# A change to a kernel

A Trainium2 kernel in raw Bass. Each change is traced through the code before it is run; then its result is given, and at the end why.

## The inputs

The reference program's inputs, by name, type and shape:

~~~text
x: float32 [16, 128, 256]
ctx_2048: float32 [16, 128, 256]
mask_BxSxS2_ff0: float32 [16, 128, 128]
g_xattn: float32 [4]
g_ffn: float32 [4]
L0_xattn_Wq: float32 [512, 256]
L0_xattn_Wk: float32 [256, 64]
L0_xattn_Wv: float32 [256, 64]
L0_xattn_Wsk: float32 [256, 64]
L0_xattn_Wsv: float32 [256, 64]
L0_xattn_Wo: float32 [256, 256]
L0_ffn_router_w: float32 [8, 256]
L0_ffn_w1: float32 [8, 256, 128]
L0_ffn_w2: float32 [8, 256, 128]
L0_ffn_w3: float32 [8, 128, 256]
L1_xattn_gamma: float32 []
L1_ffn_gate_w: float32 [8, 256]
L1_ffn_expert_w: float32 [8, 256, 256]
L1_ffn_expert_b: float32 [8, 256]
L2_xattn_wq: float32 [256, 256]
L2_xattn_bq: float32 [256]
L2_xattn_wk: float32 [256, 256]
L2_xattn_bk: float32 [256]
L2_xattn_wv: float32 [256, 256]
L2_xattn_bv: float32 [256]
L2_xattn_wo: float32 [256, 256]
L2_xattn_bo: float32 [256]
L2_ffn_factors: float32 [8, 256, 256]
L2_ffn_bias: float32 [256]
L3_ffn_w12: float32 [8, 256, 256]
L3_ffn_w3: float32 [8, 256, 128]
L3_ffn_router_w: float32 [8, 256]
L3_ffn_expert_bias: float32 [8]
L3_ffn_sw1: float32 [1024, 256]
L3_ffn_sw2: float32 [1024, 256]
L3_ffn_sw3: float32 [256, 1024]
~~~

## The kernel

This version passes the check below. Parts that the changes do not touch are left out, as marked.

~~~python
import numpy as np
from contextlib import ExitStack
import concourse.bass as bass
from concourse import mybir
F32 = mybir.dt.float32
BF16 = mybir.dt.bfloat16
F32R = mybir.dt.float32r
U32 = mybir.dt.uint32
ALU = mybir.AluOpType
ACT = mybir.ActivationFunctionType
AX = mybir.AxisListType
NB = 16
T = 128
C = 256
NC = C // 128
# ... lines 16 to 19 left out
NQB = T // QB
# ... lines 21 to 23 left out
KEYS_T = [64, 64, 128, 128]
KEYS_Q = [(0, 32), (0, 64), (0, 96), (32, 96)]
FILLS_Q = [(0, 0, 4), (1, 0, 4), (2, 0, 2), (2, 2, 2), (3, 0, 2), (3, 2, 2)]
FILLS_T = [(0, 2), (1, 2), (2, 0), (2, 1), (3, 0), (3, 1)]
TOP_E = 8
class Flag:
    def __init__(self, sem, per, credit=0, base=0):
        self.sem, self.per, self.credit = sem, per, base + credit
        self.given = credit
    def at(self, item, k):
        return item * self.per + (k + self.credit)
def bass_program(nc, a, out, n_stages=8):
    ctx = ExitStack()
    with ctx:
        def sb(name, shape, dt=F32):
            return ctx.enter_context(nc.sbuf_tensor(name, shape, dt))
        def sem(name):
            return ctx.enter_context(nc.semaphore(name))
        def flag(name, per, credit=0):
            return Flag(sem(name), per, credit)
        psum = ctx.enter_context(nc.psum_tensor("psum", [128, 8 * 512], F32))
        def bank(n, k=1):
            return psum[:, 512 * n:512 * (n + k)]
        x = sb("x", [128, NB, C])
# ... lines 48 to 54 stand in the diff
        stats = sb("stats", [128, 4, 6])
        mv = sb("mv", [128, 4, 2])
        veps = sb("veps", [128, 4, 1])
# ... lines 58 to 60 left out
        xnT = sb("xnT", [128, 2, NC, 2 * T])
        zero_ready = sem("zero_ready")
        waited = sem("waited")
        w_attn = sb("w_attn", [128, 2560])
        w0x = w_attn[:, 0:768].rearrange("p (c n) -> p c n", c=NC)
        w0c = w_attn[:, 768:1536].rearrange("p (c n) -> p c n", c=NC)
        w0o = w_attn[0:64, 1536:2560].rearrange("p (g n) -> p g n", g=G0)
        ext0 = sb("ext0", [128, HK0 * sum(2 * k for k in KEYS_T)], BF16)
        mxq0 = sb("mxq0", [128, 128], BF16)
        ohq0 = sb("ohq0", [128, 128], BF16)
        ctxT = sb("ctxT", [128, 2, NC, T])
# ... lines 72 to 81 left out
        PT = sb("PT", [128, 12 * 512])
        rden = sb("rden", [128, 512])
        bc_sb = sb("bc_sb", [128, 512])
        sel0 = sb("sel0", [128, 64])
# ... lines 86 to 89 left out
        v0 = arena[:, 10240:14080].rearrange("p (s c w) -> p s c w", s=2, c=3)
        w1a = arena[:, 0:4096].rearrange("p (e c v m) -> p e c v m", e=TOP_E, c=NC, v=2)
        w1b = arena[:, 4096:6144].rearrange("p (e n) -> p e n", e=TOP_E)
        w3e = arena[:, 6144:10240].rearrange("p (c n) -> p c n", c=NC)
        w7a = arena[:, 0:8192].rearrange("p (e c v m) -> p e c v m", e=16, c=NC, v=2)
# ... lines 95 to 100 stand in the diff
        staging = PT[:, 0:4096]
        half = sb("half", [128, 2, 9])
        lg = sb("lg", [128, 2, TOP_E])
        sg8 = sb("sg8", [128, 2, TOP_E])
        sel8 = sb("sel8", [128, 2, TOP_E])
# ... lines 106 to 109 left out
        th = sb("th", [128, 2, 8])
# ... lines 111 to 124 left out
        sel2s = sb("sel2s", [68, 128])
        v2_ready = sem("v2_ready")
        sel2 = sb("sel2", [96, 8, 128], BF16)
# ... lines 128 to 138 left out
        bkc = sb("bkc", [128, 4])
        rows4 = sb("rows4", [128, 5, C])
        qwT = sb("qwT", [128, 2, NC, C], BF16)
        qw = sb("qw", [128, 2, 2, C], BF16)
        wsc = sb("wsc", [128, 4, 2, 2])
        diag = staging[:, 1024:1536].rearrange("p (n m) -> p n m", n=4)
        onesf = sb("onesf", [128, 128])
        qsc = sb("qsc", [128, 2, 4])
        qt_f = sb("qt_f", [128, C])
# ... lines 148 to 154 left out
        v4_ready = sem("v4_ready")
# ... lines 156 to 161 left out
        fsum = kv_f[:].rearrange("p s c k -> p (s c k)").rearrange("p (c n) -> p c n", c=NC)
        fb = sb("fb", [128, C])
        gs5 = sb("gs5", [128, 1])
        qo = sb("qo", [128, C], BF16)
        qoT = sb("qoT", [128, NC, T], BF16)
        with nc.sbuf_tensor("q_parts", [128, 2, H0, R0], BF16) as q_parts:
# ... lines 168 to 176 stand in the diff
        w_loaded = [sem(f"w_loaded{k}") for k in range(8)]
        prep_w = Flag(sem("prep_w"), 0)
        f = {}
        shared = {}
        def stage_flags(s, names, n_items=NB):
            for n, per, credit in names:
                count = NB // 2 if n[-1] in "01" else NB if (n, per, credit) in LN else n_items
# ... lines 184 to 189 left out
        def give(eng, keys):
            for key in keys:
                fl = f.get(key)
                if fl and fl.given and (key[1], fl.given) not in given:
                    given.add((key[1], fl.given))
                    eng.sem_inc(fl.sem, fl.given)
# ... lines 196 to 226 left out
        ends[0] = (x_done.sem, NB)
        for s in (1, 3, 5, 7):
            fl = f[s, "acc"]
            ends[s] = (fl.sem, fl.at(NB // 2, 0))
        for n, s in enumerate((2, 4, 6)):
            ends[s] = (x_done.sem, NB * (n + 2))
        block = ctx.enter_context(nc.Block())
        def items(eng, front, back, n=NB, unroll=2):
# ... lines 235 to 237 left out
                    back(i * unroll + u, u % 2, lambda v=u: front(i * unroll + (v + 1), (v + 1) % 2, i + (v + 1) // 2))
            for b in range(n - unroll, n):
                nxt = (lambda v=b: front(v + 1, (v + 1) % 2, (v + 1) // 2)) if b + 1 < n else (lambda: None)
# ... lines 241 to 252 stand in the diff
                    load(i * 2 + (u + 2), u)
        def ln_stats(s, dve, b, slot, i4):
            F = lambda n: f[s, n]
# ... lines 256 to 259 left out
        def ln_apply(s, dve, b, i4, out_):
            F = lambda n: f[s, n]
            dve.wait_ge(F("rstd").sem, F("rstd").at(b, 1))
            nc.vector.tensor_scalar(out_, x[:, b], mv[:, i4, 0:1], rstd[:, i4], ALU.subtract, ALU.mult).then_inc(F("xn").sem, 1)
        def rstd_step(st, pool):
            F = lambda n: f[st, n]
            def rs(b, s):
                pool.wait_ge(F("mv").sem, F("mv").at(b, 1))
                plain(pool)
                nc.gpsimd.tensor_scalar(veps[:, s], mv[:, s, 1:2], EPS_LN, None, ALU.add).then_inc(F("veps").sem, 1)
# ... lines 270 to 278 left out
        def split3(V, eng, src, dst, res, fl, item, k0=0):
            if V is nc.gpsimd:
                plain(eng)
            V.tensor_copy(dst(0), src).then_inc(fl.sem, 1)
            eng.wait_ge(fl.sem, fl.at(item, k0 + 1))
            V.tensor_tensor(res, src, dst(0), ALU.subtract).then_inc(fl.sem, 1)
            eng.wait_ge(fl.sem, fl.at(item, k0 + 2))
            if V is nc.gpsimd:
                plain(eng)
            V.tensor_copy(dst(1), res).then_inc(fl.sem, 1)
            eng.wait_ge(fl.sem, fl.at(item, k0 + 3))
            V.tensor_tensor(dst(2), res, dst(1), ALU.subtract).then_inc(fl.sem, 1)
# ... lines 291 to 301 left out
        def s0_dve(dve):
# ... lines 303 to 306 left out
            def split(b, s):
                P = F("parts")
# ... lines 309 to 312 left out
                V.tensor_copy(qp(0, 3), qv.unsqueeze(2).to_broadcast([128, H0, 3, D0])).then_inc(P.sem, 1)
# ... lines 314 to 316 left out
                V.tensor_copy(kp(0), kf).then_inc(P.sem, 1)
                V.tensor_copy(kp(1), kf)
                V.tensor_copy(kp(5), kf)
                dve.wait_ge(P.sem, P.at(b, 1))
                V.tensor_tensor(rv, qv, qp(0, 1).rearrange("p h o d -> p h (o d)"), ALU.subtract).then_inc(P.sem, 1)
                dve.wait_ge(P.sem, P.at(b, 2))
                V.tensor_tensor(kr, kf, kp(0), ALU.subtract).then_inc(P.sem, 1)
                dve.wait_ge(P.sem, P.at(b, 3))
                V.tensor_copy(qp(1, 2), rv.unsqueeze(2).to_broadcast([128, H0, 2, D0])).then_inc(P.sem, 1)
                dve.wait_ge(P.sem, P.at(b, 4))
                V.tensor_copy(kp(2), kr)
                V.tensor_copy(kp(3), kr).then_inc(P.sem, 1)
                dve.wait_ge(P.sem, P.at(b, 5))
                V.tensor_tensor(qp(5, 1).rearrange("p h o d -> p h (o d)"), rv, qp(1, 1).rearrange("p h o d -> p h (o d)"), ALU.subtract)
                dve.wait_ge(P.sem, P.at(b, 6))
                V.tensor_tensor(kp(4), kr, kp(3), ALU.subtract).then_inc(P.sem, 1)
# ... lines 333 to 336 left out
                V.tensor_copy(vv[:, 0:2], kvv).then_inc(P.sem, 1)
            def finish(p):
                wait("pv", p, 1)
                V.reciprocal(rden[64:72], bank(3)[64:72]).then_inc(F("rden").sem, 1)
# ... lines 341 to 343 left out
                V.tensor_tensor(oT0[:].rearrange("p g (b q) -> p b g q", b=NQB), bank(3)[0:64].rearrange("p (b g q) -> p b g q", b=NQB, g=G0),
                                bc_sb[0:64].rearrange("p (b g q) -> p b g q", b=NQB, g=G0), ALU.mult).then_inc(F("oT").sem, 1)
            def update(p):
                wait("y", p, 1)
                V.scalar_tensor_tensor(x[:, p], bank(2)[:, 0:C], gates[:, 0:1], x[:, p], ALU.mult, ALU.add).then_inc(x_done.sem, 1)
            def first():
# ... lines 350 to 355 stand in the diff
                for k, (qb, j, m) in enumerate(FILLS_Q):
                    w = 2 * KEYS_Q[qb][1]
                    wait("sq", b, k + 1)
                    src = bank(4 + 2 * (k % 2), 2).rearrange("p (e c) -> p e c", e=2)[:, :, 0:m * w].rearrange("p e (j w) -> p e j w", w=w)
                    V.tensor_reduce(mx0[:, qb, j:j + m].rearrange("p j e -> p e j"), src, axis=AX.X, op=ALU.max, negate=True).then_inc(F("mx").sem, 1)
                wait("mx", b, 6)
                split3(V, dve, mx0[:].rearrange("p q j e -> p (q j e)"), lambda r: mxp0[:, r], mxr0[:], F("mparts"), b)
# ... lines 363 to 365 left out
                V.tensor_copy(mxq0[0:96, :], bank(2).bitcast(BF16)[0:96, 0:128]).then_inc(F("mxT").sem, 1)
# ... lines 367 to 375 left out
        def s0_act(act):
# ... lines 377 to 380 left out
            def copy_xnT(b, s):
                wait("xnT_psum", b, 1)
                A.copy(xnT[:, s, :, 0:T], bank(0)[:, 0:C].rearrange("p (c t) -> p c t", c=NC)).then_inc(F("xnT").sem, 1)
# ... lines 384 to 390 left out
            def body(p, b, n, s, turn, turn_b):
                wait("kT_psum", b, 1)
                A.copy(kT0[:], bank(1).bitcast(BF16).rearrange("p (j c t) -> p j c t", j=4, c=2)).then_inc(F("qkT").sem, 1)
                for k in range(2):
                    wait("qT_psum", b, k + 1)
                    src = bank(1 + (k + 1) % 2).bitcast(BF16).rearrange("p (j g b q) -> p j b g q", j=2, g=G0, b=NQB)
                    A.copy(qT0[:, 2 * k], src[:, 0])
                    A.copy(qT0[:, 2 * k + 1], src[:, 1]).then_inc(F("qkT").sem, 1)
# ... lines 399 to 407 left out
        def s0_pe(pe):
# ... lines 409 to 454 left out
            def body(p, b, n, s, turn, turn_b):
                if p is not None:
                    values(p, 1 - s, (0, 1))
                P = F("parts")
# ... lines 459 to 477 left out
                for k, (qb, j0, m) in enumerate(FILLS_Q):
                    k0, w = KEYS_Q[qb]
# ... lines 480 to 500 left out
                nc.tensor.transpose(bank(2).bitcast(BF16)[0:96, 0:128], mxp0[:].rearrange("p a r -> p (a r)"), identb[:]).then_inc(F("mxT_psum").sem, 1)
# ... lines 502 to 520 left out
                    t.then_inc(F("st").sem, 1)
# ... lines 522 to 535 left out
                output(p)
            pipeline(pe, first, body, last)
# ... lines 538 to 543 stand in the diff
            for u in range(2):
                ln_apply(st, dve, 2 * p + u, 2 * s + u, xn[:, s, u])
        def ff_front_pe(st, pe, p, s):
            F = lambda n: f[st, n]
            pe.wait_ge(F("xn").sem, F("xn").at(2 * p + 1, 1))
            for c in range(NC):
# ... lines 550 to 552 left out
        def ff_front_act(st, act, p, s):
            F = lambda n: f[st, n]
            act.wait_ge(F("xnT_psum").sem, F("xnT_psum").at(p, 1))
            nc.scalar.copy(xnT[:, s], bank(0).rearrange("p (c t) -> p c t", c=NC)).then_inc(F("xnT").sem, 1)
# ... lines 557 to 567 left out
        def router_dve(st, dve, p):
# ... lines 569 to 576 left out
            def settle(back=0):
                dve.wait_ge(R.sem, R.at(p, k[0] - back))
            dve.wait_ge(F("lg_psum").sem, F("lg_psum").at(p, 1))
            V.tensor_copy(lg[:], bank(1)[:, 0:16].rearrange("p (u e) -> p u e", u=2)).then_inc(F("lg").sem, 1)
            src = lg
            dve.wait_ge(F("lg").sem, F("lg").at(p, 1))
            if st == 7:
# ... lines 584 to 588 left out
                src = sel8
# ... lines 590 to 633 left out
        def glu_pe(st, pe):
            F = lambda n: f[st, n]
            MM = nc.tensor.matmul
            wa, wb, n = (w1a, w1b, 8) if st == 1 else (w7a, w7b, 16)
            def front(p, s, turn):
                ff_front_pe(st, pe, p, s)
            def back(p, s, nxt):
                router_pe(st, pe, p, s)
                for j in range(n + 1):
                    if j < n:
                        pe.wait_ge(F("h").sem, F("h").at(p, j - 1))
                        for v in range(2):
                            for c in range(NC):
                                t = MM(bank(2 + j % 2)[:, 256 * v:256 * (v + 1)], wa[:, j, c, v], xnT[:, s, c], start=(c == 0), stop=(c == NC - 1))
                        t.then_inc(F("up").sem, 1)
                    if j == n // 2:
                        nxt()
                    if j > 0:
                        i = j - 1
                        pe.wait_ge(F("h").sem, F("h").at(p, i + 1))
                        if i < 8:
                            pe.wait_ge(F("acc").sem, F("acc").at(p, i - 1 if (st == 1 or i >= 2) else -1))
                        elif i == 8:
                            pe.wait_ge(F("acc").sem, F("acc").at(p, 0))
                        for u in range(2):
                            o = bank(4 + i % 2 if i < 8 else 6)[:, C * u:C * (u + 1)]
                            if i < 8:
                                t = MM(o, hT[:, i % 2, T * u:T * (u + 1)], wb[:, i], start=True, stop=True)
                            else:
                                t = MM(o, hT[:, i % 2, T * u:T * (u + 1)], wb[:, i], start=(i == 8 and u == 0), stop=(i == n - 1), skip_group_check=True)
                        t.then_inc(F("y").sem, 1)
            items(pe, front, back, n=NB // 2)
# ... lines 666 to 680 left out
        def glu_dve(st, dve):
# ... lines 682 to 686 left out
            def back(p, s, nxt):
# ... lines 688 to 693 left out
                for j in range(n + 1):
                    if j < n:
                        dve.wait_ge(F("silu").sem, F("silu").at(p, j + 1))
                        dve.wait_ge(F("y").sem, F("y").at(p, j - 1))
                        V.tensor_tensor(hT[:, j % 2], sil[:, j % 2], bank(2 + j % 2)[:, 256:512], ALU.mult).then_inc(F("h").sem, 1)
                    if 0 < j <= 8:
                        i = j - 1
                        dve.wait_ge(F("y").sem, F("y").at(p, i + 1))
                        if i > 0:
                            dve.wait_ge(acc.sem, acc.at(p, i))
# ... lines 704 to 709 stand in the diff
                    V.scalar_tensor_tensor(x[:, bass.ds(2 * p, 2)], bank(6).rearrange("p (u c) -> p u c", u=2), gates[:, 7:8], x[:, bass.ds(2 * p, 2)],
                                           ALU.mult, ALU.add).then_inc(acc.sem, 1)
            items(dve, front, back, n=NB // 2)
        def s3_pe(pe):
            F = lambda n: f[3, n]
            MM = nc.tensor.matmul
            def front(p, s, turn):
                ff_front_pe(3, pe, p, s)
            def back(p, s, nxt):
                router_pe(3, pe, p, s)
                for j in range(4):
                    if j == 2:
                        nxt()
                    pe.wait_ge(F("acc").sem, F("acc").at(p, 4 * j - 4))
                    for u in range(2):
                        o = bank(2 + 2 * (j % 2) + u)
                        for c in range(NC):
                            MM(o, xnT[:, s, c, T * u:T * (u + 1)], w3e[:, c, 512 * j:512 * (j + 1)], start=(c == 0), stop=False)
                        t = MM(o, ones96[:], ebias[:, 512 * j:512 * (j + 1)], start=False, stop=True)
                    t.then_inc(F("y").sem, 1)
            items(pe, front, back, n=NB // 2)
# ... lines 731 to 737 left out
        def s3_dve(dve):
# ... lines 739 to 741 left out
            def back(p, s, nxt):
# ... lines 743 to 745 left out
                for j in range(4):
                    dve.wait_ge(F("y").sem, F("y").at(p, j + 1))
                    for e in range(2):
                        for u in range(2):
# ... lines 750 to 752 left out
                            nc.vector.scalar_tensor_tensor(x[:, 2 * p + u], bank(2 + 2 * (j % 2) + u)[:, C * e:C * (e + 1)], cw[:, u, 2 * j + e:2 * j + e + 1],
                                                           x[:, 2 * p + u], ALU.mult, ALU.add).then_inc(acc.sem, 1)
# ... lines 755 to 774 left out
        def s5_dve(dve):
# ... lines 776 to 779 left out
            def back(p, s, nxt):
                nxt()
                xs = x[:, bass.ds(2 * p, 2)]
                V.tensor_tensor(xs, xs, fb[:].unsqueeze(1).to_broadcast([128, 2, C]), ALU.add).then_inc(F("bias").sem, 1)
                dve.wait_ge(F("bias").sem, F("bias").at(p, 1))
                dve.wait_ge(F("y").sem, F("y").at(p, 1))
                V.scalar_tensor_tensor(xs, bank(2 + s).rearrange("p (u c) -> p u c", u=2), gs5[:], xs, ALU.mult, ALU.add).then_inc(F("acc").sem, 1)
            items(dve, front, back, n=NB // 2)
        POS_Q, POS_K = (0, 1, 0, 1, 0, 2), (0, 0, 1, 1, 2, 0)
        def s2_sp(sp):
# ... lines 790 to 802 left out
            for u in range(2):
                sp.wait_ge(c_out[u], 16 * (NB // 2))
# ... lines 805 to 810 stand in the diff
            with sp.Fori(0, NB // 2 - 1) as i:
                for u in range(2):
                    b, n = i * 2 + u, i * 2 + (u + 2)
                    store_q(n, u, i + 1)
                    sp.wait_ge(F("st").sem, F("st").at(b, 4))
# ... lines 816 to 819 left out
        def s2_pool(pool):
            F = lambda n: f[2, n]
            P = nc.gpsimd
            rs = rstd_step(2, pool)
            def lay(b, s, turn, wait=True):
# ... lines 825 to 831 left out
                P.tensor_copy(v2b[:, s, :, 64:640].rearrange("p l (h w) -> p l h w", h=4)[:, :, :, 0:16], raw[:, :, 4:8]).then_inc(F("v").sem, 1)
            P.memset(tail, 0.0).then_inc(v2_ready, 1)
            P.memset(rd2[:], 0.0).then_inc(v2_ready, 1)
# ... lines 835 to 852 left out
        def s2_dve(dve):
# ... lines 854 to 857 left out
            def operands(b, s):
                ln_apply(2, dve, b, s, xn[:, s, 0])
                P = F("parts")
# ... lines 861 to 868 left out
                V.scalar_tensor_tensor(q_tmp[64:128], bank(3)[64:128, C:2 * C], gg[64:128], bc_sb[64:128, 0:C], ALU.mult, ALU.mult).then_inc(F("on").sem, 1)
# ... lines 870 to 875 left out
            def body(p, b, n, s, turn, turn_b):
                if n is not None:
                    ln_stats(2, dve, n, None, s)
                for k in range(4):
                    wait("sq", b, k + 1)
                    V.tensor_reduce(mx2[:, k // 2, 4 * (k % 2):4 * (k % 2) + 4], bank(4 + 2 * (k % 2), 2).rearrange("p (h l) -> p h l", h=4),
                                    axis=AX.X, op=ALU.max, negate=True).then_inc(F("mx").sem, 1)
# ... lines 883 to 901 left out
                    act.wait_ge(F("st").sem, F("st").at(b, k + 1))
                    nc.scalar.activation(PT[:, 1024 * k:1024 * (k + 1)], bank(4 + 2 * (k % 2), 2), ACT.Exp, scale=0.25).then_inc(F("p").sem, 1)
            pipeline(act, lambda: act.wait_ge(v2_ready, 2), body, lambda p, s: sums(p), ahead=2)
        def s2_pe(pe):
# ... lines 906 to 922 left out
            def spread(p):
                wait("rden", p, 1)
                MM(bank(2)[:, 0:C], sel2s[0:68], rd2[:], start=True, stop=True).then_inc(F("bc_psum").sem, 1)
            def body(p, b, n, s, turn, turn_b):
# ... lines 927 to 949 left out
                for k in range(4):
# ... lines 951 to 954 left out
                    for j in range(2):
                        h = 2 * k + j
                        for lt in range(2):
                            o = bank(4 + 2 * (k % 2) + j)[:, 256 * lt:256 * (lt + 1)]
                            MM(o, sel2[:, h], mxq2[:], start=True, stop=False)
                            t = MM(o, kop[:, s, h, 128 * lt:128 * (lt + 1)], qop[:, s, h], start=False, stop=True)
                    t.then_inc(F("st").sem, 1)
            def last(p, s):
# ... lines 963 to 1021 stand in the diff
                sp.dma_start(ctxT[:, s], a["ctxT"][:, b]).then_inc(F(f"ctx_loaded{s}").sem, 16)
                sp.dma_start(msk[:, s, 0], a["mask"][:, b]).then_inc(F(f"msk_loaded{s}").sem, 16)
                sp.dma_start(msk[:, s, 1], a["maskT"][:, b]).then_inc(F(f"msk_loaded{s}").sem, 16)
            load(0, 0)
            load(1, 1)
            with sp.Fori(0, NB // 2 - 1) as i:
# ... lines 1028 to 1032 left out
        def s4_pool(pool):
            F = lambda n: f[4, n]
            P = nc.gpsimd
            rs = rstd_step(4, pool)
            def split(b, s, turn, wait=True):
# ... lines 1038 to 1040 left out
                    pool.wait_ge(F("st").sem, F("st").at(b, -2))
                    plain(pool)
                P.tensor_copy(mskp[:, s, :, 0], msk[:, s]).then_inc(F("msk").sem, 1)
                pool.wait_ge(F("msk").sem, F("msk").at(b, 1))
                P.tensor_tensor(mskp[:, s, :, 1], msk[:, s], mskp[:, s, :, 0].bitcast(F32), ALU.subtract).then_inc(F("msk").sem, 1)
# ... lines 1046 to 1053 left out
        def s4_dve(dve):
# ... lines 1055 to 1062 left out
            def scale(b, s):
                wait("q_psum", b, 1)
                D = F("qdve")
                V.scalar_tensor_tensor(q_tmp[:], bank(1)[:, 0:C], qsc[:, s, 1:2], rows4[:, 3], ALU.mult, ALU.mult).then_inc(D.sem, 1)
# ... lines 1067 to 1081 left out
                t.then_inc(F("on").sem, 1)
# ... lines 1083 to 1160 left out
        def s4_pe(pe):
# ... lines 1162 to 1220 left out
            def body(p, b, n, s, turn, turn_b):
# ... lines 1222 to 1237 left out
                nc.tensor.transpose(bank(2).bitcast(BF16)[0:48, 0:128], mxp4[:].rearrange("p r h -> p (r h)"), identb[:]).then_inc(F("mxT_psum").sem, 1)
# ... lines 1239 to 1249 left out
                    t.then_inc(F("st").sem, 1)
# ... lines 1251 to 1268 left out
        def s6_sp(sp):
            F = lambda n: f[6, n]
            def load(b, s):
                sp.dma_start(ctxT[:, s], a["ctxT"][:, b]).then_inc(F(f"ctx_loaded{s}").sem, 16)
# ... lines 1273 to 1278 stand in the diff
                    load(i * 2 + (u + 2), u)
        sgm = PT[:, 0:1024].rearrange("p (s n m) -> p s n m", s=2, n=2)
        def s6_dve(dve):
# ... lines 1282 to 1285 left out
            def back(b, s, nxt):
                nxt()
                dve.wait_ge(F("y").sem, F("y").at(b, 1))
                nc.vector.scalar_tensor_tensor(x[:, b], bank(4 + s)[:, 0:C], gates[:, 3:4], x[:, b], ALU.mult, ALU.add).then_inc(x_done.sem, 1)
# ... lines 1290 to 1298 left out
        def s6_pe(pe):
            F = lambda n: f[6, n]
            MM = nc.tensor.matmul
            def front(b, s, turn):
                pe.wait_ge(F("xn").sem, F("xn").at(b, 1))
                pe.wait_ge(F(f"ctx_loaded{s}").sem, F(f"ctx_loaded{s}").at(turn, 32))
# ... lines 1305 to 1307 left out
            def back(b, s, nxt):
                nxt()
                pe.wait_ge(F("s").sem, F("s").at(b, 1))
                pe.wait_ge(x_done.sem, b + (3 * NB - 1))
# ... lines 1312 to 1316 left out
        c_parts = Flag(sem("c_parts"), 4)
        c_out = [sem("c_out0"), sem("c_out1")]
        def ctx_pipeline(pool, fetch):
# ... lines 1320 to 1333 left out
            with pool.Fori(1, NB // 2 - 1) as i:
                for u in range(2):
                    one(i * 2 + u, u, i, False, False)
            for u in range(2):
# ... lines 1338 to 1364 stand in the diff
            sp.dma_start(out, x[:]).then_inc(done, 16)
# ... lines 1366 to 1382 stand in the diff
            give(act, [(0, "p")])
            s0_act(act)
            for s, prog in enumerate((None, lambda: glu_act(1, act), lambda: s2_act(act), lambda: s3_act(act), lambda: s4_act(act),
# ... lines 1386 to 1448 stand in the diff
                s6_dve(dve)
            if n_stages > 7:
                stage_over(dve, 7)
# ... lines 1452 to 1458 stand in the diff
                fetch(0, 0)
                fetch(1, 1)
                ctx_pipeline(pool, fetch)
            for s in range(1 if n_stages > 2 else 0, n_stages):
                stage_over(pool, s)
                if s == 2:
# ... lines 1465 to 1470 stand in the diff
                    nc.gpsimd.memset(v4, 0.0).then_inc(v4_ready, 1)
                    pool.wait_ge(v4_ready, 1)
                    for g in range(4):
                        t = nc.gpsimd.memset(v4[:, :, :, 69 * g + 64:69 * g + 65], 1.0)
                    t.then_inc(v4_ready, 1)
# ... lines 1476 to 1498 stand in the diff
        return ((u + 0x7FFF + ((u >> 16) & 1)) >> 16).astype(np.uint16)
    def back(bits):
        return (bits.astype(np.uint32) << 16).view(np.float32)
    def chunks(w):
        return np.ascontiguousarray(w.reshape(NC, 128, -1).transpose(1, 0, 2))
    d = {}
    d["x"] = np.ascontiguousarray(inp["x"].transpose(1, 0, 2))
# ... lines 1506 to 1542 left out
    def units(gate, value, down):
        up = np.stack([gate, value], 2).reshape(-1, NC, 128, 2, 128).transpose(2, 0, 1, 3, 4)
        return up.reshape(128, -1), down.transpose(1, 0, 2).reshape(128, -1)
    up, down = units(inp["L0_ffn_w1"], inp["L0_ffn_w2"], inp["L0_ffn_w3"])
    d["w13"] = np.ascontiguousarray(np.concatenate([up, down, chunks(inp["L1_ffn_expert_w"].transpose(2, 0, 1).reshape(C, -1)).reshape(128, -1)], 1))
    w12 = inp["L3_ffn_w12"].transpose(0, 2, 1)
    s1, s2 = (inp[n].reshape(8, 128, C).transpose(0, 2, 1) for n in ("L3_ffn_sw1", "L3_ffn_sw2"))
    down = np.concatenate([inp["L3_ffn_w3"].transpose(0, 2, 1), inp["L3_ffn_sw3"].T.reshape(8, 128, C)])
    d["w7"] = np.ascontiguousarray(np.concatenate(units(np.concatenate([w12[:, :, :128], s1]), np.concatenate([w12[:, :, 128:], s2]), down), 1))
# ... lines 1552 to 1560 stand in the diff
    sel[0:4, 64:] = np.repeat(np.eye(4), 16, 1)
    sel[64:, 0:64] = np.repeat(np.eye(4), 16, 1)
    d["sel2s"] = sel
    sel = np.zeros((96, 8, 128), np.float32)
# ... lines 1565 to 1599 left out
~~~

## The check

Each version is built for the chip and then run in the instruction-level simulator with its race detector on. The run must end, and the outputs must be finite and agree with the reference within bounds. A version can fail by a data race, a semaphore race, a deadlock, NaN or inf, wrong values, a read of memory that it has not written, or a refusal by the build. The simulator fills memory that was never written with NaN and refuses most reads of bytes that still belong to an earlier tile.

## Change 1, to the kernel above

~~~diff
--- before.py
+++ after.py
@@ -48,7 +48,8 @@
         ident = sb("ident", [128, 128])
         identb = sb("identb", [128, 128], BF16)
         gates = sb("gates", [128, 9])
-        loaded_x = sem("loaded_x")
+        loaded_x = [sem("loaded_x0"), sem("loaded_x1")]
+        loaded_later = sem("loaded_later")
         loaded_c = sem("loaded_c")
         gates_ready = sem("gates_ready")
         x_done = Flag(sem("x_done"), 1)
@@ -95,6 +96,9 @@
         w7b = arena[:, 8192:12288].rearrange("p (e n) -> p e n", e=16)
         wr = sb("wr", [128, 3, NC, TOP_E])
         iota8 = sb("iota8", [128, TOP_E])
+        eb_n = sb("eb_n", [128, 16])
+        eb_r = sb("eb_r", [128, 16])
+        eb_p = sb("eb_p", [128, 3, 16], BF16)
         ebias = sb("ebias", [96, TOP_E * C], BF16)
         ones96 = sb("ones96", [96, 128], BF16)
         sbias = sb("sbias", [128, TOP_E])
@@ -168,9 +172,11 @@
             kop = q_parts[:].rearrange("p s h r -> p (s h r)")[0:96].rearrange("p (s h n) -> p s h n", s=2, h=8)
         mskp = sb("mskp", [128, 2, 2, 2, T], F32R)
         ident_r = sb("ident_r", [128, 128], F32R)
-        eb_f = PT[0:96, 0:2048]
-        eb_r = PT[0:96, 2048:4096]
-        eb_b = PT[0:96, 4096:5120].bitcast(BF16)
+        eb_in, eb_out, eb_loaded = sem("eb_in"), sem("eb_out"), sem("eb_loaded")
+        eb_split = Flag(sem("eb_split"), 5, 1)
+        factors = PT[:, 2048:6144]
+        fsum_ready = sem("fsum_ready")
+        escr = nc.dram_tensor("escr", (3, TOP_E * C), BF16, kind="Internal").ap()
         kscr = nc.dram_tensor("kscr", (NB, 3, 128, C), BF16, kind="Internal").ap()
         qscr = nc.dram_tensor("qscr", (2, 3, 128, C), BF16, kind="Internal").ap()
         ends = {}
@@ -241,12 +247,13 @@
                 back(b, b % 2, nxt)
         def plain(eng):
             eng.sem_inc(waited, 1)
+        def s0_sp_first(sp):
+            for b in range(2):
+                sp.dma_start(ctxT[:, b], a["ctxT"][:, b]).then_inc(f[0, f"ctx_loaded{b}"].sem, 16)
         def s0_sp(sp):
             F = lambda n: f[0, n]
             def load(b, s):
                 sp.dma_start(ctxT[:, s], a["ctxT"][:, b]).then_inc(F(f"ctx_loaded{s}").sem, 16)
-            load(0, 0)
-            load(1, 1)
             with sp.Fori(0, NB // 2 - 1) as i:
                 for u in range(2):
                     sp.wait_ge(F("qkv_psum").sem, F("qkv_psum").at(i * 2 + u, 1))
@@ -350,6 +357,7 @@
                 ln_stats(0, dve, 0, None, 0)
                 ln_apply(0, dve, 0, 0, xn[:, 0, 0])
                 split(0, 0)
+                dve.wait_ge(loaded_x[1], 16)
             def body(p, b, n, s, turn, turn_b):
                 if n is not None:
                     ln_stats(0, dve, n, None, 1 - s)
@@ -538,6 +546,57 @@
         def stage_over(eng, s):
             if s > 0:
                 eng.wait_ge(*ends[s - 1])
+        MAGIC = 1.5 * 2 ** 23
+        def quant(dve, src, dst, sc, tmp, fl, item, k0, amax_done=False):
+            V = nc.vector
+            def settle(k):
+                dve.wait_ge(fl.sem, fl.at(item, k0 + k))
+            V.tensor_reduce(sc[:, 0:1], src, axis=AX.X, op=ALU.max, apply_absolute_value=True).then_inc(fl.sem, 1)
+            settle(1)
+            V.tensor_scalar(sc[:, 1:2], sc[:, 0:1], 1.0 / 127.0, 1e-8, ALU.mult, ALU.max).then_inc(fl.sem, 1)
+            settle(2)
+            V.reciprocal(sc[:, 2:3], sc[:, 1:2]).then_inc(fl.sem, 1)
+            settle(3)
+            V.tensor_scalar(tmp, src, sc[:, 2:3], 127.0, ALU.mult, ALU.min).then_inc(fl.sem, 1)
+            settle(4)
+            V.tensor_scalar(tmp, tmp, -127.0, MAGIC, ALU.max, ALU.add).then_inc(fl.sem, 1)
+            settle(5)
+            V.tensor_scalar(dst, tmp, MAGIC, None, ALU.subtract).then_inc(fl.sem, 1)
+        wq_n = staging[:, 0:1024].rearrange("p (w o c) -> p w o c", w=2, o=2)
+        wprep = Flag(sem("wprep"), 0)
+        wprep_pe = sem("wprep_pe")
+        def s4_weight_quant(dve, n):
+            w, o = n // 2, n % 2
+            k = 7 * n
+            if n == 0:
+                dve.wait_ge(w_loaded[4], 16)
+            else:
+                dve.wait_ge(wprep.sem, k)
+            quant(dve, wq_n[:, w, o], qw[:, w, o], wsc[:, n].rearrange("p a b -> p (a b)"), qt_f[:], wprep, 0, k)
+            nc.vector.tensor_scalar(diag[:, n], ident[:], wsc[:, n].rearrange("p a b -> p (a b)")[:, 1:2], None, ALU.mult).then_inc(wprep.sem, 1)
+        def s4_weights_dve(dve):
+            V = nc.vector
+            k = 28
+            dve.wait_ge(wprep_pe, 1)
+            V.tensor_scalar(rows4[:, 3], bank(1)[:, 0:256], 0.25, None, ALU.mult)
+            V.tensor_scalar(rows4[:, 4], bank(1)[:, 256:512], gates[:, 2:3], None, ALU.mult)
+            V.tensor_scalar(rows4[:, 0], rows4[:, 0], 0.25, None, ALU.mult)
+            V.tensor_scalar(rows4[:, 2], rows4[:, 2], gates[:, 2:3], None, ALU.mult)
+            for w in range(2):
+                t = V.tensor_copy(qwT[:, w], bank(2 + w).bitcast(BF16)[:, 0:512].rearrange("p (c o) -> p c o", c=2))
+            t.then_inc(wprep.sem, 1)
+            k += 1
+            dve.wait_ge(wprep.sem, k)
+            return k
+        def s4_weights_pe(pe):
+            pe.wait_ge(wprep.sem, 28)
+            for w in range(2):
+                for o in range(2):
+                    nc.tensor.matmul(bank(1)[:, 256 * w + 128 * o:256 * w + 128 * (o + 1)], onesf[:], diag[:, 2 * w + o], start=True, stop=True)
+                    for c in range(2):
+                        t = nc.tensor.transpose(bank(2 + w).bitcast(BF16)[:, 256 * c + 128 * o:256 * c + 128 * (o + 1)], qw[:, w, o, 128 * c:128 * (c + 1)], identb[:])
+            t.then_inc(wprep_pe, 1)
+            pe.wait_ge(wprep.sem, 29)
         def ff_front_dve(st, dve, p, s):
             for u in range(2):
                 ln_stats(st, dve, 2 * p + u, None, 2 * s + u)
@@ -704,6 +763,9 @@
                         for u in range(2):
                             t = V.scalar_tensor_tensor(x[:, 2 * p + u], bank(4 + i % 2)[:, C * u:C * (u + 1)], cw[:, u, i:i + 1], x[:, 2 * p + u], ALU.mult, ALU.add)
                         t.then_inc(acc.sem, 1)
+                if st == 1 and n_stages > 4 and type(p) is int and p >= NB // 2 - 2:
+                    for q in range(2):
+                        s4_weight_quant(dve, 2 * (p - NB // 2 + 2) + q)
                 if st == 7:
                     dve.wait_ge(F("y").sem, F("y").at(p, 16))
                     dve.wait_ge(acc.sem, acc.at(p, 8))
@@ -805,6 +867,7 @@
             for b in range(2):
                 load_k(b, b)
                 load_v(b, b)
+            stage_over(sp, 2)
             for b in range(2):
                 store_q(b, b, 0)
                 load_q(b, b, 0)
@@ -963,59 +1026,6 @@
                 values(p, s, range(8))
                 spread(p)
             pipeline(pe, lambda: None, body, last, ahead=2)
-        MAGIC = 1.5 * 2 ** 23
-        def quant(dve, src, dst, sc, tmp, fl, item, k0, amax_done=False):
-            V = nc.vector
-            def settle(k):
-                dve.wait_ge(fl.sem, fl.at(item, k0 + k))
-            V.tensor_reduce(sc[:, 0:1], src, axis=AX.X, op=ALU.max, apply_absolute_value=True).then_inc(fl.sem, 1)
-            settle(1)
-            V.tensor_scalar(sc[:, 1:2], sc[:, 0:1], 1.0 / 127.0, 1e-8, ALU.mult, ALU.max).then_inc(fl.sem, 1)
-            settle(2)
-            V.reciprocal(sc[:, 2:3], sc[:, 1:2]).then_inc(fl.sem, 1)
-            settle(3)
-            V.tensor_scalar(tmp, src, sc[:, 2:3], 127.0, ALU.mult, ALU.min).then_inc(fl.sem, 1)
-            settle(4)
-            V.tensor_scalar(tmp, tmp, -127.0, MAGIC, ALU.max, ALU.add).then_inc(fl.sem, 1)
-            settle(5)
-            V.tensor_scalar(dst, tmp, MAGIC, None, ALU.subtract).then_inc(fl.sem, 1)
-        wq_n = staging[:, 0:1024].rearrange("p (w o c) -> p w o c", w=2, o=2)
-        wprep = Flag(sem("wprep"), 0)
-        wprep_pe = sem("wprep_pe")
-        def s4_weights_dve(dve):
-            dve.wait_ge(v4_ready, 2)
-            k = 0
-            for w in range(2):
-                for o in range(2):
-                    n = 2 * w + o
-                    if k:
-                        dve.wait_ge(wprep.sem, k)
-                    quant(dve, wq_n[:, w, o], qw[:, w, o], wsc[:, n].rearrange("p a b -> p (a b)"), qt_f[:], wprep, 0, k)
-                    k += 6
-                    V = nc.vector
-                    V.tensor_scalar(diag[:, n], ident[:], wsc[:, n].rearrange("p a b -> p (a b)")[:, 1:2], None, ALU.mult).then_inc(wprep.sem, 1)
-                    k += 1
-            dve.wait_ge(wprep_pe, 1)
-            V.tensor_copy(ident_r[:], ident[:])
-            V.tensor_scalar(rows4[:, 3], bank(1)[:, 0:256], 0.25, None, ALU.mult)
-            V.tensor_scalar(rows4[:, 4], bank(1)[:, 256:512], gates[:, 2:3], None, ALU.mult)
-            V.tensor_scalar(rows4[:, 0], rows4[:, 0], 0.25, None, ALU.mult)
-            V.tensor_scalar(rows4[:, 2], rows4[:, 2], gates[:, 2:3], None, ALU.mult)
-            for w in range(2):
-                t = V.tensor_copy(qwT[:, w], bank(2 + w).bitcast(BF16)[:, 0:512].rearrange("p (c o) -> p c o", c=2))
-            t.then_inc(wprep.sem, 1)
-            k += 1
-            dve.wait_ge(wprep.sem, k)
-            return k
-        def s4_weights_pe(pe):
-            pe.wait_ge(wprep.sem, 28)
-            for w in range(2):
-                for o in range(2):
-                    nc.tensor.matmul(bank(1)[:, 256 * w + 128 * o:256 * w + 128 * (o + 1)], onesf[:], diag[:, 2 * w + o], start=True, stop=True)
-                    for c in range(2):
-                        t = nc.tensor.transpose(bank(2 + w).bitcast(BF16)[:, 256 * c + 128 * o:256 * c + 128 * (o + 1)], qw[:, w, o, 128 * c:128 * (c + 1)], identb[:])
-            t.then_inc(wprep_pe, 1)
-            pe.wait_ge(wprep.sem, 29)
         def s4_sp(sp):
             F = lambda n: f[4, n]
             def load(b, s):
@@ -1273,6 +1283,7 @@
                 sp.dma_start(cnat[:, s], a["ctx"][:, b]).then_inc(F(f"ctx_loaded{s}").sem, 16)
             load(0, 0)
             load(1, 1)
+            stage_over(sp, 6)
             with sp.Fori(0, NB // 2 - 1) as i:
                 for u in range(2):
                     sp.wait_ge(F("y").sem, F("y").at(i * 2 + u, 1))
@@ -1338,27 +1349,35 @@
                 one(NB - 2 + u, u, NB // 2 - 1, False, True)
         @block.sync
         def _(sp):
-            for q in range(4):
-                sp.dma_start(x[:, 4 * q:4 * q + 4], a["x"][:, 4 * q:4 * q + 4]).then_inc(loaded_x, 16)
+            sp.dma_start(x[:, 0:2], a["x"][:, 0:2]).then_inc(loaded_x[0], 16)
+            for t, name in ((w0x, "w0x"), (w0c, "w0c")):
+                sp.dma_start(t, a[name]).then_inc(loaded_c, 16)
+            s0_sp_first(sp)
+            sp.dma_start(w0o, a["w0o"]).then_inc(loaded_c, 16)
+            sp.dma_start(x[:, 2:NB], a["x"][:, 2:NB]).then_inc(loaded_x[1], 16)
             sp.dma_start(arena[:, 0:10240], a["w13"]).then_inc(w_loaded[1], 16)
+            for t, name in ((wr, "wr"), (iota8, "iota8"), (sel2s, "sel2s"), (sbias, "sbias"), (bkc, "bkc"), (fb, "fb")):
+                sp.dma_start(t[:], a[name]).then_inc(loaded_later, 16)
+            sp.dma_start(rows4[:, 0:3], a["rows4"]).then_inc(loaded_later, 16)
+            sp.dma_start(sel2[:], a["sel2"].bitcast(BF16)).then_inc(loaded_later, 16)
             s0_sp(sp)
+            if n_stages > 1:
+                stage_over(sp, 1)
+                sp.dma_start(wq_n, a["w4n"].rearrange("p (w o c) -> p w o c", w=2, o=2)).then_inc(w_loaded[4], 16)
             if n_stages > 2:
-                stage_over(sp, 2)
                 s2_sp(sp)
                 sp.dma_start(wkT, a["wkT"]).then_inc(w_loaded[3], 16)
                 sp.dma_start(wvT, a["wvT"]).then_inc(w_loaded[3], 16)
                 sp.dma_start(sel4, a["sel4"].bitcast(BF16)).then_inc(w_loaded[3], 16)
             if n_stages > 3:
                 stage_over(sp, 3)
-                sp.dma_start(staging[:, 0:1024], a["w4n"]).then_inc(w_loaded[4], 16)
+                sp.dma_start(factors, a["w5"]).then_inc(w_loaded[5], 16)
             if n_stages > 4:
                 stage_over(sp, 4)
                 s4_sp(sp)
                 stage_over(sp, 5)
                 sp.dma_start(arena[:, 0:12288], a["w7"]).then_inc(w_loaded[7], 16)
-                sp.dma_start(staging, a["w5"]).then_inc(w_loaded[5], 16)
             if n_stages > 6:
-                stage_over(sp, 6)
                 s6_sp(sp)
             sp.wait_ge(*ends[n_stages - 1])
             done = sem("stored")
@@ -1366,17 +1385,13 @@
             sp.wait_ge(done, 16)
         @block.scalar
         def _(act):
-            n = 0
-            for t, name in ((ident, "ident"), (gates, "gates"), (w0x, "w0x"), (w0c, "w0c"), (w0o, "w0o"), (wr, "wr"), (iota8, "iota8"), (sel0, "sel0"), (sel2s, "sel2s"),
-                            (sbias, "sbias"), (bkc, "bkc"), (fb, "fb")):
+            for t, name in ((ident, "ident"), (gates, "gates"), (sel0, "sel0")):
                 act.dma_start(t[:], a[name]).then_inc(loaded_c, 16)
-            act.dma_start(rows4[:, 0:3], a["rows4"]).then_inc(loaded_c, 16)
-            for t, name in ((ext0, "ext0"), (mxq0, "mxq0"), (ohq0, "ohq0"), (sel2, "sel2")):
-                act.dma_start(t[:], a[name].bitcast(BF16)).then_inc(loaded_c, 16)
             for s in range(2):
                 act.dma_start(q_parts[:, s], a["q_const"].bitcast(BF16)).then_inc(loaded_c, 16)
                 act.dma_start(k_parts[:, s], a["k_const"].bitcast(BF16)).then_inc(loaded_c, 16)
-            act.dma_start(eb_f, a["eb"]).then_inc(loaded_c, 16)
+            for t, name in ((ohq0, "ohq0"), (mxq0, "mxq0"), (ext0, "ext0")):
+                act.dma_start(t[:], a[name].bitcast(BF16)).then_inc(loaded_c, 16)
             act.wait_ge(loaded_c, LOADS_0)
             A = nc.scalar
             A.activation(gates[:, 0:8], gates[:, 0:8], ACT.Tanh).then_inc(gates_ready, 1)
@@ -1386,63 +1401,58 @@
                                       lambda: s5_act(act), lambda: s6_act(act), lambda: glu_act(7, act))):
                 if 0 < s < n_stages:
                     stage_over(act, s)
+                    if s == 1:
+                        act.wait_ge(loaded_later, LOADS_1)
                     prog()
         @block.vector
         def _(dve):
             V = nc.vector
-            dve.wait_ge(loaded_c, LOADS_0)
-            dve.wait_ge(loaded_x, 64)
             V.memset(minus_half[:], -0.5)
-            V.memset(v0, 0.0)
+            V.memset(v0[:, 0], 0.0)
             V.memset(qpad[:], 0.0)
             V.memset(onesf[:], 1.0)
             V.memset(ones96[:], 1.0)
             V.memset(mxq2[:], 0.0)
             V.memset(mxq4[:], 0.0)
             V.memset(dl[:], 0.0)
-            V.memset(th[:], 0.0)
-            V.tensor_copy(identb[:], ident[:]).then_inc(zero_ready, 1)
-            dve.wait_ge(zero_ready, 1)
+            V.memset(th[:], 0.0).then_inc(zero_ready, 1)
+            dve.wait_ge(zero_ready, 2)
             for h in range(HK0):
                 V.memset(v0[:, :, :, 73 * h + 64:73 * h + 65], 1.0)
             give(dve, [(s, n) for s in (1, 3, 5, 7) for n in ("h", "acc", "lg")])
+            dve.wait_ge(loaded_c, LOADS_0)
+            dve.wait_ge(loaded_x[0], 16)
             G = prep_w
-            V.tensor_copy(eb_b, eb_f).then_inc(G.sem, 1)
-            dve.wait_ge(G.sem, 1)
-            V.tensor_copy(ebias[0:32], eb_b[0:32])
-            V.tensor_tensor(eb_r, eb_f, eb_b, ALU.subtract).then_inc(G.sem, 1)
-            dve.wait_ge(G.sem, 2)
-            V.tensor_copy(eb_b, eb_r).then_inc(G.sem, 1)
-            dve.wait_ge(G.sem, 3)
-            V.tensor_copy(ebias[32:64], eb_b[32:64])
-            V.tensor_tensor(ebias[64:96], eb_r[64:96], eb_b[64:96], ALU.subtract).then_inc(G.sem, 1)
-            dve.wait_ge(G.sem, 4)
+            V.tensor_copy(identb[:], ident[:])
             dve.wait_ge(gates_ready, 1)
             V.tensor_scalar(half[:, 0], gates[:], 0.5, None, ALU.mult)
             V.tensor_scalar(half[:, 1], gates[:], -0.5, None, ALU.mult)
             V.tensor_scalar(gs5[:], gates[:, 6:7], float(8.0 ** -0.5), None, ALU.mult)
-            V.tensor_scalar(fb[:], fb[:], gates[:, 6:7], None, ALU.mult)
             V.tensor_tensor(gg[:], gates[:, 1:2], gates[:, 8:9], ALU.mult).then_inc(G.sem, 1)
-            dve.wait_ge(G.sem, 5)
+            dve.wait_ge(G.sem, 1)
             s0_dve(dve)
             if n_stages > 1:
                 stage_over(dve, 1)
+                dve.wait_ge(loaded_later, LOADS_1)
                 glu_dve(1, dve)
             if n_stages > 2:
                 stage_over(dve, 2)
+                if n_stages > 4:
+                    s4_weights_dve(dve)
                 s2_dve(dve)
             if n_stages > 3:
                 stage_over(dve, 3)
                 s3_dve(dve)
             if n_stages > 4:
                 stage_over(dve, 4)
-                dve.wait_ge(w_loaded[4], 16)
-                s4_weights_dve(dve)
+                V.tensor_copy(ident_r[:], ident[:]).then_inc(G.sem, 1)
+                dve.wait_ge(G.sem, 2)
+                dve.wait_ge(v4_ready, 2)
                 s4_dve(dve)
             if n_stages > 5:
                 stage_over(dve, 5)
-                dve.wait_ge(w_loaded[5], 16)
-                V.tensor_reduce(fsum.rearrange("p c n -> p (c n)"), staging.rearrange("p (r m) -> p m r", r=8), axis=AX.X, op=ALU.add).then_inc(G.sem, 1)
+                V.tensor_scalar(fb[:], fb[:], gates[:, 6:7], None, ALU.mult).then_inc(G.sem, 1)
+                dve.wait_ge(G.sem, 3)
                 s5_dve(dve)
             if n_stages > 6:
                 stage_over(dve, 6)
@@ -1452,7 +1462,19 @@
                 glu_dve(7, dve)
         @block.gpsimd
         def _(pool):
-            pool.wait_ge(zero_ready, 1)
+            P = nc.gpsimd
+            P.memset(v0[:, 1], 0.0).then_inc(zero_ready, 1)
+            pool.wait_ge(zero_ready, 2)
+            if n_stages > 3:
+                pool.dma_start(eb_n[:], a["eb"]).then_inc(eb_in, 16)
+                P.memset(ebias[:].bitcast(F32), 0.0).then_inc(eb_split.sem, 1)
+                pool.wait_ge(eb_in, 16)
+                split3(P, pool, eb_n[:], lambda r: eb_p[:, r], eb_r[:], eb_split, 0)
+                pool.wait_ge(eb_split.sem, 5)
+                pool.dma_start(escr.rearrange("r (p n) -> p r n", p=128), eb_p[:]).then_inc(eb_out, 16)
+                pool.wait_ge(eb_out, 16)
+                for r in range(3):
+                    pool.dma_start(ebias[32 * r:32 * r + 1], escr[r:r + 1]).then_inc(eb_loaded, 16)
             if n_stages > 2:
                 def fetch(b, u):
                     pool.dma_start(cnat[:, u], a["ctx"][:, b]).then_inc(c_in[u], 16)
@@ -1465,6 +1487,12 @@
                     s2_pool(pool)
                 elif s == 4:
                     s4_pool(pool)
+                    pool.wait_ge(w_loaded[5], 16)
+                    fv = factors.rearrange("p (r c n) -> p r c n", r=8, c=NC)
+                    P.tensor_copy(fsum, fv[:, 0]).then_inc(fsum_ready, 1)
+                    for k in range(1, 8):
+                        pool.wait_ge(fsum_ready, k)
+                        P.tensor_tensor(fsum, fsum, fv[:, k], ALU.add).then_inc(fsum_ready, 1)
                 else:
                     pool_stage(s, pool)
                 if s == 3:
@@ -1476,23 +1504,27 @@
         @block.tensor
         def _(pe):
             pe.wait_ge(loaded_c, LOADS_0)
-            pe.wait_ge(prep_w.sem, 5)
+            pe.wait_ge(prep_w.sem, 1)
             give(pe, [(1, "y")])
             s0_pe(pe)
-            for s, prog in enumerate((None, lambda: glu_pe(1, pe), lambda: s2_pe(pe), lambda: s3_pe(pe), lambda: (s4_weights_pe(pe), s4_pe(pe)),
+            for s, prog in enumerate((None, lambda: glu_pe(1, pe), lambda: (s4_weights_pe(pe) if n_stages > 4 else None, s2_pe(pe)), lambda: s3_pe(pe), lambda: s4_pe(pe),
                                       lambda: s5_pe(pe), lambda: s6_pe(pe), lambda: glu_pe(7, pe))):
                 if 0 < s < n_stages:
                     stage_over(pe, s)
                     if s in (1, 3):
                         pe.wait_ge(w_loaded[1], 16)
+                        pe.wait_ge(loaded_later, LOADS_1)
+                    if s == 3:
+                        pe.wait_ge(eb_loaded, 48)
                     if s == 4:
                         pe.wait_ge(w_loaded[3], 48)
                     if s == 5:
-                        pe.wait_ge(prep_w.sem, 6)
+                        pe.wait_ge(fsum_ready, 8)
                     if s == 7:
                         pe.wait_ge(w_loaded[7], 16)
                     prog()
-LOADS_0 = 16 * (12 + 1 + 4 + 4 + 1)
+LOADS_0 = 16 * (2 + 1 + 3 + 4 + 3)
+LOADS_1 = 16 * 8
 def layouts(inp):
     def bf16(v):
         u = np.ascontiguousarray(v, np.float32).view(np.uint32).astype(np.uint64)
@@ -1552,9 +1584,7 @@
     d["wr"] = np.ascontiguousarray(np.stack([chunks(inp[n].T) for n in ("L0_ffn_router_w", "L1_ffn_gate_w", "L3_ffn_router_w")], 1))
     d["iota8"] = np.ascontiguousarray(np.broadcast_to(np.arange(8, dtype=np.float32), (128, 8)))
     d["sbias"] = np.ascontiguousarray(np.broadcast_to(inp["L3_ffn_expert_bias"], (128, 8)))
-    eb = np.zeros((96, TOP_E * C), np.float32)
-    eb[0:96:32] = inp["L1_ffn_expert_b"].reshape(-1)
-    d["eb"] = eb
+    d["eb"] = np.ascontiguousarray(inp["L1_ffn_expert_b"].reshape(128, 16))
     d["ctx"] = np.ascontiguousarray(inp["ctx_2048"].transpose(1, 0, 2))
     d["ctxT16"] = np.ascontiguousarray(inp["ctx_2048"].reshape(NB, 8, 16, 2, 128).transpose(4, 0, 3, 1, 2).reshape(128, NB, 256))
     sel = np.zeros((68, 128), np.float32)
~~~

### Trace

1. The diff, hunk by hunk.
- `loaded_x` becomes two semaphores; `loaded_later` is new.
- `eb_n`, `eb_r`, `eb_p` become small SBUF tensors.
- PT aliases for `eb` go; `factors = PT[:, 2048:6144]`, `escr`, `eb_*` and `fsum_ready` arrive.
- `s0_sp_first` takes over the first two context loads.
- `first` gains a wait for `loaded_x[1]`.
- The quantiser moves up and is split: `s4_weight_quant` runs in stage 1, `s4_weights_dve` and `s4_weights_pe` in stage 2 (banks 1, 2, 3).
- `stage_over(sp, 2)` moves behind the K/V prefetch, and `stage_over(sp, 6)` behind the stage 6 prefetch.
- SP and ACT load lists are redistributed.
- DVE preparation shrinks; Pool builds `ebias` and `fsum`.
- PE waits, `LOADS_0`, `LOADS_1` and the host `eb` layout change.

2. Load counts. On `loaded_c`, ACT issues 3 (`ident`, `gates`, `sel0`), 4 (`q_parts`, `k_parts` twice) and 3 (`ohq0`, `mxq0`, `ext0`); SP issues `w0x`, `w0c`, `w0o`. That is 13, and 2+1+3+4+3 = 13. On `loaded_later` there are 6 + `rows4` + `sel2` = 8. Both waits ask for the full total, so partial completions of different DMAs cannot satisfy them. ACT, DVE and PE wait for `LOADS_1` at stage 1.

3. `x`. `first` touches only `x[:, 0]`, covered by `loaded_x[0]`. `dve.wait_ge(loaded_x[1], 16)` then precedes `body`, whose `ln_stats` first reaches beyond item 0. SP issues that DMA without waiting on DVE, so no cycle arises.

4. `zero_ready`. DVE increments on the `th` memset, Pool on `v0[:, 1]`, and both wait for 2. The ones written into `v0` therefore follow both halves' zeros. Did Pool rely on the old `zero_ready` implying `loaded_c`? The printed Pool code reads `cnat` (own semaphore), `mv` (waited) and `minus_half`, which precedes `th`. Nothing printed reads an ACT-loaded tensor unguarded.

5. `identb` now follows `loaded_c` and precedes the `gg` increment to `prep_w` = 1; PE waits for 1. Later increments are `ident_r` (2) and `fb` (3), and DVE waits for 2 and 3. The numbers agree.

6. `eb`. `Flag(sem, 5, 1)` gives `at(0, k) = k + 1`. The `ebias` memset raises it to 1; the four steps of `split3` raise it to 2, 3, 4, 5, matching waits 2, 3, 4 and the closing wait 5. `eb_out` reaches 16 before `escr` is read back. Three row loads give 48, and PE waits `eb_loaded, 48` at stage 3. Flat index `p * 16 + n` over 128 × 16 is the 2048-element bias order. Rows 0, 32, 64 hold the parts, the rest is zero, so `ones96` sums three parts. The memset also lies before the row loads through wait 5.

7. Stage 1 quantising. `items` with n = 8, unroll 2 runs 6 and 7 as Python integers, so the condition holds there only; n is 0, 1, then 2, 3. Each call increments `wprep` 6 times in `quant` and once for `diag`: 7, 14, 21, 28. Call n starts with a wait for 7n, so `qt_f` is not overwritten early. The first call waits for `w_loaded[4]`, whose DMA SP issues after `ends[0]`; no later DVE work is needed for it, so no deadlock follows.

8. Can stage 2 overwrite `wq_n` or `diag` (PT 0:1536) while they are read, since `ends[1]` counts only `acc`? ACT's `Exp` writes PT after `F("st")`, which PE raises only after `s4_weights_pe`; that begins with `pe.wait_ge(wprep.sem, 28)`. The Trainium skill's TensorE page has matmuls start and complete in program order, so `st` follows the `diag` reads. Ordered. Whether stage 1 uses PT itself is in unprinted lines.

9. Banks 1, 2, 3 at the start of stage 2. PE has passed `ends[1]`; stage 1's reads of `up` precede `h`, `y` and `acc`. DVE reads these banks after `wprep_pe`, and PE writes again only after 29. DVE raises 29 on the last copy. No bank conflict.

10. Removed waits in stage 4. `s4_weights_pe` used to make PE wait for `ident_r`. Now DVE writes it after `stage_over(dve, 4)`, and PE waits only for `ends[3]` and `w_loaded[3]`. Does PE read it unordered? DVE waits for `prep_w` 2 before `s4_dve`, so every stage 4 `xn` or query split comes later. PE's scores need a query projection from that `xn`, and PE is in order; `scale` waits for `q_psum` on the same chain. The first line reading `ident_r` is left out, but a mask product among the scores stands behind that chain. The `v4_ready` wait remains on DVE ahead of the same work.

11. Prefetches. `load_k` and `load_v` run after `ends[0]` and the `c_out` wait; `kop` aliases `q_parts`, whose stage 0 readers are over. `raw`'s address is not printed. Stage 6 loads of `ctxT` and `cnat` follow `stage_over(sp, 5)`, meaning stage 4, the last printed reader of `ctxT` before stage 6, is finished.

12. `factors` lands after `ends[2]`, with stage 2's PT traffic (0:4096) over. It must survive stage 4. Stage 4's exponentials are left out; `F("st").at(b, -2)` for a two-slot buffer suggests two fills per item, which at 1024 columns each would be 0:2048, disjoint. `sgm` is 0:1024, also disjoint.

13. `fsum`. One copy and seven adds give 8; Pool waits k before add k, and PE waits 8. The view `(r c n)` sums the same elements as the removed reduction. `fsum` aliases `kv_f`, and Pool now writes it while other engines may still be in stage 4. Would stage 4 read `kv_f`? No printed line does.

14. Pool's `tensor_copy(fsum, ...)` directly follows a wait, while other printed Pool copies call `plain` first. The operands are fp32 SBUF, legal for GpSimd; the Trainium skill does not say that such a copy needs anything between.

15. New SBUF is 224 bytes per partition; the total cannot be formed. About seven semaphores are added, out of the 256 on the core, of which some are reserved.

16. Weighing: the counts agree, and each moved read has an ordering line. The riskiest new access is PE's `ident_r`, closed by DVE's `dve.wait_ge(G.sem, 2)` ahead of all stage 4 `xn`. Next are `factors` in PT and the early `fsum` write, which rest partly on unseen lines. The forecast is that the version passes.

Verdict before the run: it passes the check (chance of passing: 68 in 100).

### Result

The version passed the check.

## Why change 1 passed

A near version failed with a data race:

~~~text
RaceCondition: Single-core race (core 0)
WRITE(q_parts) without proper synchronization with prior op WRITE(eb_n) that updates eb_in to 16, but this WRITE only waited on eb_in >= 0. Both are SDMA packets (numbered per (queue, engine) ring, over the whole run, in the order their producers registered them): prior is packets on SWDGE queue 0 (qPoolDynamic) engines 0,1,2,3,4,5,6,7,8,9,10,11,12,13,14,15 (#0 on engine 0); current is packets on HWDGE queue of Activation (qActDynamicHW) engines 0,1,2,3,4,5,6,7,8,9,10,11,12,13,14,15 (#5 on engine 0): different DMA queues, and nothing but a waited semaphore orders packets across queues. Remedy: [cut]
[cut]
~~~

From that version to this one:

~~~diff
--- before.py
+++ after.py
@@ -97,4 +97,7 @@
         wr = sb("wr", [128, 3, NC, TOP_E])
         iota8 = sb("iota8", [128, TOP_E])
+        eb_n = sb("eb_n", [128, 16])
+        eb_r = sb("eb_r", [128, 16])
+        eb_p = sb("eb_p", [128, 3, 16], BF16)
         ebias = sb("ebias", [96, TOP_E * C], BF16)
         ones96 = sb("ones96", [96, 128], BF16)
@@ -170,7 +173,4 @@
         mskp = sb("mskp", [128, 2, 2, 2, T], F32R)
         ident_r = sb("ident_r", [128, 128], F32R)
-        eb_n = sb("eb_n", [128, 16])
-        eb_r = sb("eb_r", [128, 16])
-        eb_p = sb("eb_p", [128, 3, 16], BF16)
         eb_in, eb_out, eb_loaded = sem("eb_in"), sem("eb_out"), sem("eb_loaded")
         eb_split = Flag(sem("eb_split"), 5, 1)
~~~

`with nc.sbuf_tensor("q_parts", ...) as q_parts:` frees `q_parts` when its block ends, so tensors declared after it can take those bytes while the early loads still use them. The diff shows `mskp` and `ident_r` below the block. That is safe for `ident_r` because its write stays behind `stage_over(dve, 4)`, in stage 4.

`eb_n` is different, because Pool loads it at the start. In the near version the three `eb_` tensors were declared after `ident_r`. The message names the pair: WRITE(q_parts), from ACT's `act.dma_start(q_parts[:, s], ...)`, against WRITE(eb_n), from `pool.dma_start(eb_n[:], a["eb"])`, with `eb_in` waited only at >= 0. ACT never waits for `eb_in`, and the two DMAs sit on different queues.

Here `eb_n`, `eb_r` and `eb_p` are declared beside `iota8`, before the block opens, so they share no bytes with `q_parts` and no order is needed. The deciding rules are scoped allocation in the code and, from the message and the Trainium skill's DMA page, that only a waited semaphore orders DMAs across queues. The simulator's pass does not prove the chip; the chip was not run.

The trace in hindsight. The forecast was right, but no step reached the place where it most easily breaks: step 11 says `kop` aliases `q_parts`, and step 15 counts the 224 bytes, yet neither asks which bytes the early `eb_n` load occupies. Step 4 is false in "The printed Pool code reads `cnat` (own semaphore), `mv` (waited) and `minus_half`": the printed `fetch` writes `cnat`, and no printed Pool line reads `minus_half`. Step 11 calls stage 4 "the last printed reader of `ctxT`", but the printed lines only load `ctxT`; its readers are left out. Step 14 overstates that "other printed Pool copies call `plain` first": the lines before the `v2b` copy are left out, and in `s4_pool` the `plain` stands in a deeper-indented block before the `mskp` copy. The other counts hold on recounting: 13 and 8 loads, `wprep` 28 then 29, `eb_split` 5, `fsum_ready` 8. Steps 8, 10, 11, 12 and 13 rest partly on left-out lines, and step 12's two fills are a guess. The pass settles the doubts over `ident_r`, `factors` and `fsum` for the simulator.

To carry over. When a change adds a tensor that is written early, check whether its declaration stands after a scoped tensor's block has closed, and if so what orders its first write against every access to the freed tensor's bytes.
